# A change to a kernel

A Trainium2 kernel in raw Bass. Each change is traced through the code before it is run; then its result is given, and at the end why.

## The inputs

The reference program's inputs, by name, type and shape:

~~~text
x: float32 [4, 512, 288]
cond_1152: float32 [4, 288]
L0_cond_P: float32 [288, 64]
L0_cond_W: float32 [2016, 288]
L0_cond_b: float32 [2016]
L1_cond_W_qkv: float32 [288, 864]
L1_cond_b_qkv: float32 [864]
L1_cond_W_proj: float32 [288, 288]
L1_cond_b_proj: float32 [288]
L1_cond_W_fc1: float32 [288, 1152]
L1_cond_b_fc1: float32 [1152]
L1_cond_W_fc2: float32 [1152, 288]
L1_cond_b_fc2: float32 [288]
L1_cond_W_ada: float32 [288, 1728]
L1_cond_b_ada: float32 [1728]
L2_cond_w_qkv: float32 [288, 864]
L2_cond_b_qkv: float32 [864]
L2_cond_w_proj: float32 [288, 288]
L2_cond_b_proj: float32 [288]
L2_cond_qn_g: float32 [18]
L2_cond_qn_b: float32 [18]
L2_cond_kn_g: float32 [18]
L2_cond_kn_b: float32 [18]
L2_cond_w1: float32 [288, 1152]
L2_cond_b1: float32 [1152]
L2_cond_w2: float32 [1152, 288]
L2_cond_b2: float32 [288]
L2_cond_w_ada: float32 [288, 1728]
L2_cond_b_ada: float32 [1728]
L3_cond_w_adaln: float32 [288, 1728]
L3_cond_b_adaln: float32 [1728]
L3_cond_w_qkv: float32 [288, 864]
L3_cond_b_qkv: float32 [864]
L3_cond_w_proj: float32 [288, 288]
L3_cond_b_proj: float32 [288]
L3_cond_w_gate: float32 [288, 4]
L3_cond_w1: float32 [4, 288, 1152]
L3_cond_b1: float32 [4, 1152]
L3_cond_w2: float32 [4, 1152, 288]
L3_cond_b2: float32 [4, 288]
~~~

## The kernel

This version passes the check below. Parts that the changes do not touch are left out, as marked.

~~~python
from contextlib import ExitStack
import numpy as np
import concourse.bass as bass
from concourse import mybir
F32 = mybir.dt.float32
F32R = mybir.dt.float32r
ALU = mybir.AluOpType
ACT = mybir.ActivationFunctionType
AX = mybir.AxisListType.X
B, N, C = 4, 512, 288
H, HD = 16, 18
FF = 4 * C
D = 64
LAYERS = 3
EXPERTS = (1, 1, 4)
TT = N // 128
FT = FF // 128
NM = 3
MROWS = (126, 126, 36)
SCALE = float(HD) ** -0.5
LN_EPS, QK_EPS = 1e-6, 1e-5
VW = HD + 1
ORDER = [7 * m + j for j in range(7) for m in range(NM) if 7 * m + j < H]
START = [ORDER.index(j) for j in range(7)]
WIDTH = [len([m for m in range(NM) if 7 * m + j < H]) for j in range(7)]
# ... lines 26 to 29 left out
STEPS = 4 * B
SQUARINGS, DEGREE = 14, 6
ROUNDS = DEGREE - 1 + SQUARINGS
EBASE = [sum(EXPERTS[:l]) for l in range(LAYERS + 1)]
BANK = ("ln", "q", "k", "v", "qtok", "ktok", "max", "proj")
PLAIN = (
    [(2, "ln", 1, 2), (4, "q", 1, 0), (5, "q", 1, 1), (6, "q", 1, 2), (7, "k", 1, 0)],
    [(0, "k", 1, 1), (3, "k", 1, 2), (4, "proj", -1, 0), (6, "proj", -1, 1)],
    [(0, "proj", -1, 2), (2, "proj", -1, 3), (4, "v", 1, 0), (6, "v", 1, 1)] + [(4 + t, "stats", 2, t) for t in range(TT)],
    [(0, "v", 1, 2), (0, "mean", 2, 0), (2, "v", 1, 3), (2, "scale", 2, 0), (3, "scale", 2, 1), (4, "ln", 2, 0),
     (6, "ln", 2, 1)])
NORMED = (
    [(1, "kvar", 1, 1), (3, "ktok", 1, 2), (4, "q", 1, 0), (5, "kvar", 1, 2), (5, "ktok", 1, 3), (5, "q", 1, 1),
     (6, "q", 1, 2), (6, "proj", -1, 0), (7, "kvar", 1, 3), (7, "proj", -1, 1)],
    [(t, "stats", 2, t) for t in range(TT)] +
    [(0, "proj", -1, 2), (1, "k", 1, 0), (3, "k", 1, 1), (4, "k", 1, 2), (4, "proj", -1, 3), (4, "mean", 2, 0),
     (5, "v", 1, 0), (5, "v", 1, 1), (5, "scale", 2, 0), (6, "v", 1, 2), (6, "v", 1, 3), (6, "scale", 2, 1),
     (7, "ln", 2, 0)],
    [(0, "ln", 2, 1), (3, "ln", 2, 2), (4, "qtok", 2, 0), (5, "qvar", 2, 0), (6, "qtok", 2, 1), (7, "qvar", 2, 1)],
    [(0, "qtok", 2, 2), (2, "qvar", 2, 2), (3, "qtok", 2, 3), (5, "qvar", 2, 3), (5, "ktok", 2, 0), (7, "kvar", 2, 0),
     (7, "ktok", 2, 1)])
def plan(layer, s):
    b, g = divmod(s, 4)
# ... lines 53 to 71 stand in the diff
            if (kind, t) != ("k", 1):
                out.append((at, kind + "var", 1, t))
    return sorted(out, key=lambda x: x[0])
EPILOGUE = [("out", STEPS - 1, k) for k in range(4)] + [("proj", B - 1, t) for t in range(TT)]
def all_order(layer):
    seq = prologue(layer) + [x[1:] for x in warm_up(layer)]
    for s in range(STEPS):
        seq += [x[1:] for x in plan(layer, s)]
    return seq + EPILOGUE
def misc_order(layer):
    return [key for key in all_order(layer) if key[0] in BANK]
def norm_plan(layer, b, f):
    if f == 1 and EXPERTS[layer] > 1:
        return [("gate", b, 0)]
    if f >= 6 and b + 1 < B:
        return [("ln", b + 1, f - 6)]
    return []
def norm_order(layer):
    seq = [("ln", 0, c) for c in range(3)]
    for b in range(B):
        for f_ in range(FT):
            seq += norm_plan(layer, b, f_)
    return seq
def number(orders):
    out, n = [], 0
    for seq in orders:
        out.append({key: n + i for i, key in enumerate(seq)})
        n += len(seq)
    return out
def build(nc, a, out):
    with ExitStack() as ctx:
        def sb(name, shape, dt=F32, where=ctx):
            return where.enter_context(nc.sbuf_tensor(name, shape, dt))
        ps = ctx.enter_context(nc.psum_tensor("ps", [128, 8, 512], F32))
        gate_rows = nc.dram_tensor("gate_rows", (LAYERS, B, 2, C), F32).ap()
        X = sb("X", [128, B * TT, C])
        ident = sb("ident", [128, 128])
        ada = sb("ada", [128, LAYERS, 3, 4, B])
        stats = sb("stats", [128, TT, 6])
# ... lines 111 to 127 left out
        WA = sb("WA", [128, LAYERS, 3, 6 * C], F32, p0)
        bacol = sb("bacol", [128, LAYERS, 3, 4], F32, p0)
        barow = sb("barow", [B, LAYERS, 2, C], F32, p0)
        grow = sb("grow", [B, LAYERS, 2, C], F32, p0)
# ... lines 132 to 150 left out
        Q3 = sb("Q3", [100, H, N], F32R, pa)
        mrow = Q3[96:100, 0, :]
        K3 = sb("K3", [96, H, N], F32R, pa)
        stage = sb("stage", [126, 2, 2, NM, N], F32R, pa)
        Pr = sb("Pr", [128, 2, 4, N], F32, pa)
        V = sb("V", [128, 2, TT, 320], F32, pa)
        HQ = sb("HQ", [128, 5, N], F32R, pa)
        WQ = sb("WQ", [128, 5, 3 * C], F32R, pa)
# ... lines 159 to 164 left out
        qkcol = sb("qkcol", [126, 2, NM, 2], F32, pa)
# ... lines 166 to 172 left out
        RawQ = Pr[:, :, :, :].rearrange("p a h n -> p (a h n)")[:, 0:9 * C].rearrange("p (s n) -> p s n", s=3)
# ... lines 174 to 197 left out
        ada_in = [sem(f"ada_in{l}") for l in range(LAYERS)]
# ... lines 199 to 232 left out
        wq_in = sem("wq_in")
        wq_split = sem("wq_split")
        wp_in = sem("wp_in")
        gate_in = sem("gate_in")
# ... lines 237 to 239 left out
        misc_full = sem("misc_full")
        misc_free = sem("misc_free")
# ... lines 242 to 252 left out
        staged = sem("staged")
# ... lines 254 to 259 left out
        att_zero = sem("att_zero")
# ... lines 261 to 270 left out
        norm_full = sem("norm_full")
# ... lines 272 to 278 left out
        qk_in = [sem(f"qk_in{j}") for j in range(7)]
        MISC = number([misc_order(l) for l in range(LAYERS)])
        NORM = number([norm_order(l) for l in range(LAYERS)])
        held = []
        for l in range(LAYERS):
# ... lines 284 to 289 stand in the diff
            return steps[0]
        pool_steps = [0]
        def pool_step():
            pool_steps[0] += 1
            return pool_steps[0]
# ... lines 295 to 298 left out
        def parts(dst, c):
            if c < 2:
                return dst[:, c, :], dst[:, 2 + c, :], slice(0, 128)
            return dst[0:96, 4, :], dst[32:64, 4, :], slice(32, 64)
        def low_of(eng, kind, i, k, h):
            if kind == "ln":
                hi, lo, rows = parts(HQ, k)
                high = hi if k < 2 else HQ[32:64, 4, :]
                return eng.tensor_tensor(lo, act32[rows, h % 2, :], high.bitcast(F32), ALU.subtract)
# ... lines 308 to 313 stand in the diff
        @block.sync
        def _(sp):
            sp.dma_start(Psb[:, 0:2, :], a["P"][0:256, :].rearrange("(s p) d -> p s d", p=128)).then_inc(p_in, 16)
            sp.dma_start(Psb[0:32, 2, :], a["P"][256:C, :]).then_inc(p_in, 16)
            sp.dma_start(T[:, :], a["P"][0:D, :]).then_inc(p_in, 16)
# ... lines 319 to 326 left out
            for l in range(LAYERS):
# ... lines 328 to 330 left out
            sp.wait_ge(ada_ev, 5 * LAYERS)
            for l in range(LAYERS):
                sp.dma_start(gate_rows[l], grow[:, l, :, :]).then_inc(gate_out, 16)
            sp.wait_ge(gate_out, 16 * LAYERS)
            phase_end(sp)
            def load3(dst, src, landed):
                sp.dma_start(dst[:, 0:2, :], src[0:256, :].rearrange("(s p) n -> p s n", p=128)).then_inc(landed, 16)
                for r in range(3):
                    sp.dma_start(dst[32 * r:32 * r + 32, 2, :], src[256:C, :]).then_inc(landed, 16)
            def wide(src):
                return src.broadcast_to([128, C])
            for l in range(LAYERS):
                phase_begin(sp, 2 * l + 1)
                load3(RawQ, a["w_qkv"][l], wq_in)
                sp.dma_start(WP[:, :, :], a["w_proj"][l]).then_inc(wp_in, 16)
                sp.dma_start(qkcol[:, :, :, :], a["qkcol"][l]).then_inc(wp_in, 16)
                sp.dma_start(vrow[:, :], wide(a["vrow"][l:l + 1])).then_inc(wp_in, 16)
                sp.dma_start(prow[:, :], wide(a["prow"][l:l + 1])).then_inc(wp_in, 16)
                for i in range(2):
                    sp.dma_start(qkrow[:, i, :], wide(a["qkrow"][l, i:i + 1])).then_inc(wp_in, 16)
# ... lines 351 to 361 stand in the diff
                                stage[HD * j:HD * j + HD, qk, part, 0:WIDTH[j], :].bitcast(F32)).then_inc(qk_in[j], 16)
                def place_max(s):
                    sp.wait_ge(misc_free, MISC[l]["max", s, 0] + 1)
# ... lines 365 to 372 stand in the diff
                    b, g = divmod(s, 4)
                    if g == 0 and b > 0:
                        place(b, 5)
                        place(b, 6)
                    if s + 1 < STEPS:
                        place_max(s + 1)
                    if b + 1 < B:
                        if g == 1:
                            sp.wait_ge(staged, 6 * (4 * l + b + 2))
                            place(b + 1, 0)
                        if g == 2:
                            place(b + 1, 1)
                            place(b + 1, 2)
                        if g == 3:
                            place(b + 1, 3)
                            place(b + 1, 4)
                phase_end(sp)
                phase_begin(sp, 2 * l + 2)
                E = EXPERTS[l]
# ... lines 392 to 413 left out
            phase_begin(sp, 2 * LAYERS + 1)
# ... lines 415 to 425 left out
        def _(pool):
# ... lines 427 to 445 left out
            def norm_root(i):
                pool.wait_ge(var_ready, i + 1)
                pool.tensor_scalar(var4[:, :], mv[:, :, 1], LN_EPS, None, ALU.add).then_inc(pool_done, 1)
                pool.wait_ge(pool_done, pool_step())
                pool.tensor_tensor(rstd[:, :], var4[:, :], neghalf[:, 0:TT], ALU.pow).then_inc(rstd_ready, 1)
                pool.wait_ge(rstd_ready, i + 1)
# ... lines 452 to 467 left out
            def head_roots(qk, b, t):
# ... lines 469 to 475 left out
                    return
                pool.tensor_tensor(r, v, neghalf[:, :], ALU.pow).then_inc(pool_done, 1)
                pool.wait_ge(pool_done, pool_step())
                x = heads_of(qk)[:, t, :].rearrange("p (h e) -> p h e", e=HD)
                pool.tensor_tensor(x, x, per_head(r), ALU.mult).then_inc(qn_ready, 1)
# ... lines 481 to 487 stand in the diff
                pool.wait_ge(pool_done, pool_step())
                pool.memset(V[:, :, :, :], 1.0).then_inc(att_zero, 1)
# ... lines 490 to 496 stand in the diff
                            pool.wait_ge(act_split, 3 * (4 * l + b) + k + 1)
                        else:
                            pool.wait_ge(staged, 6 * (4 * l + b) + 3 * "qk".index(kind) + k + 1)
                    if kind in ("qtok", "ktok") and b > 0:
                        center("qk".index(kind[0]), b, k)
                    if kind in ("qvar", "kvar"):
                        head_roots("qk".index(kind[0]), b, k)
# ... lines 504 to 510 stand in the diff
                        pool.wait_ge(norm_free, NORM[l]["ln", b, c] + 1)
# ... lines 512 to 517 stand in the diff
            dve.memset(ps[0:D, 6, 0:B * D], 0.0).then_inc(skew_zero, 1)
            dve.wait_ge(p_in, 96)
            dve.wait_ge(consts, 5)
            dve.wait_ge(silu_exp, 1)
            dve.tensor_scalar(cexp[:, :, :], cexp[:, :, :], 1.0, None, ALU.add).then_inc(dve_done, 1)
            dve.wait_ge(dve_done, step())
# ... lines 524 to 580 left out
            def ada_add(l):
                dve.wait_ge(ada_mm, l + 1)
                dve.wait_ge(ada_b_in, 16 * (1 + LAYERS))
                n = 8 * B
                for rows, lo, hi in ((128, 0, 2), (96, 2, 3)):
                    dve.tensor_tensor(
                        ada[0:rows, l, lo:hi, :, :].rearrange("p c v b -> p (c v) b"),
                        ps[0:rows, 4, 4 * B * lo:4 * B * hi].rearrange("p (x b) -> p x b", b=B),
                        bacol[0:rows, l, lo:hi, :].rearrange("p c v -> p (c v)").unsqueeze(2).broadcast_to(
                            [rows, 4 * (hi - lo), B]), ALU.add).then_inc(ada_ev, 1)
                dve.wait_ge(ada_ev, 5 * l + 2)
                for rows, lo, hi in ((128, 0, 2), (96, 2, 3)):
                    for c in range(lo, hi):
                        x = ada[0:rows, l, c, 1::2, :]
                        ins = dve.tensor_scalar(x, x, 1.0, None, ALU.add)
                ins.then_inc(ada_ev, 1)
                for i, bank in ((0, 5), (1, 7)):
                    dve.tensor_tensor(grow[:, l, i, :], ps[0:B, bank, 0:C], barow[:, l, i, :], ALU.add).then_inc(ada_ev, 1)
            for j in range(D):
# ... lines 600 to 602 left out
                for at, kind, *args in BACKGROUND:
                    if kind == "turn" and j == at:
                        skew_add()
                    if kind == "turn" and j == at + 1:
                        skew_scale()
                    if kind == "ada" and at == j - 1:
# ... lines 609 to 625 left out
            def norm_stats(b, t):
                dve.bn_stats(stats[:, t, :], X[:, TT * b + t, :]).then_inc(dve_done, 1)
                step()
            def norm_mean():
                dve.wait_ge(dve_done, steps[0])
                for t in range(TT):
                    dve.bn_aggr(mv[:, t, :], stats[:, t, :]).then_inc(dve_done, 1)
                    step()
                dve.wait_ge(dve_done, steps[0])
                dve.tensor_copy(rowt0[:, 0:TT], mv[:, :, 0]).then_inc(var_ready, 1)
            def norm_scale(i, b, tiles):
                dve.wait_ge(rstd_ready, i + 1)
                for t in tiles:
                    dve.tensor_scalar(xn[:, t, 0:C], X[:, TT * b + t, :], mv[:, t, 0:1], rstd[:, t:t + 1],
                                      ALU.subtract, ALU.mult).then_inc(dve_done, 1)
                    step()
                dve.wait_ge(dve_done, steps[0])
                for r in range(2):
                    dve.tensor_copy(xn[:, tiles[0]:tiles[-1] + 1, C + 32 * r:C + 32 * r + 32],
                                    xn[:, tiles[0]:tiles[-1] + 1, C - 32:C]).then_inc(xn_ready, 1)
            def norm(i, b, free):
                for t in range(TT):
                    norm_stats(b, t)
                norm_mean()
                free()
                norm_scale(i, b, (0, 1))
                norm_scale(i, b, (2, 3))
            def split_weights(dst, src, c):
                if c < 2:
                    dve.tensor_copy(dst[:, c, :], src[:, :]).then_inc(dve_done, 1)
                    dve.wait_ge(dve_done, step())
                    return dve.tensor_tensor(dst[:, 2 + c, :], src[:, :], dst[:, c, :].bitcast(F32), ALU.subtract)
                dve.tensor_copy(dst[0:96, 4, :], src[0:96, :]).then_inc(dve_done, 1)
                dve.wait_ge(dve_done, step())
                return dve.tensor_tensor(dst[64:96, 4, :], src[64:96, :], dst[64:96, 4, :].bitcast(F32), ALU.subtract)
            for l in range(LAYERS):
                M, W = MISC[l], NORM[l]
# ... lines 663 to 665 left out
                def work(kind, i, k):
                    if kind == "max":
                        return
                    if kind == "stats":
                        norm_stats(i, k)
                        return
                    if kind == "mean":
                        norm_mean()
                        return
                    if kind == "scale":
                        if i > 0 and k == 0:
                            dve.wait_ge(misc_full, M["ln", i - 1, 2] + 1)
                        norm_scale(8 * l + i, i, (2 * k, 2 * k + 1))
                        return
                    if kind == "out":
                        if k == 0:
                            dve.wait_ge(av_done, 4 * (STEPS * l + i + 1))
                            if i > 0:
                                dve.wait_ge(ot_ready, STEPS * l + i)
                            dve.transpose(oTok[:, :, :].rearrange("p c e -> p (c e)"), ps[:, 6, :]).then_inc(o_out, 1)
                        elif k == 1:
                            dve.wait_ge(o_out, STEPS * l + i + 1)
                            dve.reciprocal(rsum[:, :], oTok[:, :, HD]).then_inc(o_rec, 1)
                        elif k == 2:
                            dve.wait_ge(o_rec, STEPS * l + i + 1)
                            dve.tensor_tensor(oTok[:, :, :], oTok[:, :, :],
                                              rsum[:, :].unsqueeze(2).broadcast_to([128, 16, 32]), ALU.mult).then_inc(o_mul, 1)
                        else:
                            dve.wait_ge(o_mul, STEPS * l + i + 1)
                            if i >= 5:
                                dve.wait_ge(misc_full, M["proj", (i - 5) // 4, TT - 1] + 1)
                            dve.transpose(oT[:, i % 5, :], oTok[:, :, :].rearrange("p c e -> p (c e)")).then_inc(ot_ready, 1)
                        return
                    if kind in ("qvar", "kvar"):
                        qk = "qk".index(kind[0])
# ... lines 701 to 716 left out
                        dve.tensor_reduce(qstat[:, 2, k, :], sq, AX, ALU.add).then_inc(qk_var, 1)
                        if i == 0:
                            for w in ([v - 1] if k > 0 else []) + ([v] if k == TT - 1 else []):
                                dve.wait_ge(qk_root, w + 1)
                                y = heads_of(qk)[:, w % TT, :].rearrange("p (h e) -> p h e", e=HD)
# ... lines 722 to 735 stand in the diff
                                dve.wait_ge(att_zero, 2 * (l + 1))
                            if i >= 2:
                                dve.wait_ge(av_done, 4 * (STEPS * l + 4 * (i - 1)))
                        dve.tensor_tensor(
                            V[:, i % 2, k, 0:H * VW].rearrange("p (h e) -> p h e", e=VW)[:, :, 0:HD],
                            bank[:, 0:C].rearrange("p (h e) -> p h e", e=HD),
                            vrow[:, :].rearrange("p (h e) -> p h e", e=HD), ALU.add).then_inc(misc_free, 1)
                    elif kind == "proj":
                        x = ptmp[:, :]
                        dve.wait_ge(dve_done, steps[0])
                        dve.tensor_tensor(x, bank[:, 0:C], prow[:, :], ALU.add).then_inc(misc_free, 1)
                        dve.wait_ge(misc_free, n + 1)
# ... lines 748 to 751 left out
                    elif kind in ("qtok", "ktok"):
                        qk = "qk".index(kind[0])
                        t = heads_of(qk)[:, k, :]
                        if k == 0 and i > 0:
                            dve.wait_ge(misc_full, M["qk"[qk], i - 1, NM - 1] + 1)
                        dve.tensor_tensor(t, bank[:, 0:C], qkrow[:, qk, :], ALU.add).then_inc(misc_free, 1)
                        dve.wait_ge(misc_free, n + 1)
                        dve.tensor_reduce(qstat[:, 0, k, :], t.rearrange("p (h e) -> p h e", e=HD),
                                          AX, ALU.add).then_inc(qk_sum, 1)
                def negmax_unit(s, i):
                    n = 16 * (STEPS * l + s) + i
                    if i == 0 and s >= 2:
                        dve.wait_ge(misc_full, M["max", s - 2, 0] + 1)
                    dve.wait_ge(a_full, n + 1)
                    dve.tensor_reduce(negmax[:, s % 2, i % 4, i // 4:i // 4 + 1], ps[:, 3 + n % 3, :],
# ... lines 767 to 779 stand in the diff
                            work(*key)
                    negmax_unit(i // 16, i % 16)
                for s in range(STEPS):
                    for u in range(8):
                        for at, *key in plan(l, s):
                            if at == u:
                                work(*key)
                        if s + 2 < STEPS:
                            negmax_unit(s + 2, 2 * u)
                            negmax_unit(s + 2, 2 * u + 1)
                for key in EPILOGUE:
                    work(*key)
                dve.wait_ge(dve_done, steps[0])
                phase_end(dve)
                phase_begin(dve, 2 * l + 2)
# ... lines 795 to 801 stand in the diff
                    k = (EBASE[l] + e) % 2
                    dve.wait_ge(w_raw[n % 2], raw_total(n))
                    src = raw[:, n % 2, :]
                    if e > 0:
                        dve.wait_ge(acc_full, 4 * B * (EBASE[l] + e - 1)) if e > 1 or l > 0 else None
# ... lines 807 to 824 left out
                def split_hidden(n):
                    dve.wait_ge(f_free, n + 1)
                    if n >= 3:
                        U, ft = divmod(n - 3, FT)
                        if ft < FT - 1:
                            dve.wait_ge(g_used, (FT - 1) * U + ft + 1)
# ... lines 831 to 854 left out
                def choose(b):
                    dve.wait_ge(norm_full, W["gate", b, 0] + 1)
                    dve.tensor_copy(lg[:, :, :], ps[:, 7, 0:4 * TT].rearrange("p (t e) -> p t e", e=4)).then_inc(norm_free, 1)
                    dve.wait_ge(norm_free, W["gate", b, 0] + 1)
# ... lines 859 to 867 left out
                    def w(i, j):
                        p = pairs.index((i, j))
# ... lines 870 to 893 left out
                def weigh(b):
                    dve.wait_ge(cw_exp, b + 1)
                    dve.tensor_tensor(tmp4[:, 1, :, :], tmp4[:, 1, :, :], chosen[:, :, :], ALU.mult).then_inc(dve_done, 1)
                    dve.wait_ge(dve_done, step())
                    dve.tensor_reduce(top[:, 0, :], tmp4[:, 1, :, :], AX, ALU.add).then_inc(dve_done, 1)
                    dve.wait_ge(dve_done, step())
                    dve.reciprocal(top[:, 1, :], top[:, 0, :]).then_inc(dve_done, 1)
                    dve.wait_ge(dve_done, step())
# ... lines 902 to 908 stand in the diff
                    piece(0, q)
                dve.wait_ge(wg_in, wg_in_total(l))
                if E > 1:
                    for c in range(3):
                        split_weights(Wg, rawg[:, c, :], c).then_inc(wg_split, 1)
                units = [(e, b) for e in range(E) for b in range(B)]
                for v, (e, b) in enumerate(units):
                    U = B * EBASE[l] + v
                    for ft in range(FT):
                        if e == 0:
                            if ft == 4 and b + 1 < B:
                                mlp_norm(b + 1)
                            for kind, i, c in norm_plan(l, b, ft):
                                if kind == "gate":
# ... lines 923 to 928 stand in the diff
                        if e + 1 < E and b > 0 and ft in (3, 6):
                            piece(e + 1, 2 * (b - 1) + (ft == 6))
                finish(B * EBASE[l] + len(units) - 1, *units[-1])
                phase_end(dve)
        @block.scalar
        def _(act):
            act.wait_ge(p_in, 96)
            act.activation(cexp[:, :, :], ccol[:, :, :], ACT.Exp, scale=-1.0).then_inc(silu_exp, 1)
            def xt_copy(b, c):
                n = 3 * b + c
                rows = 128 if c < 2 else 32
# ... lines 940 to 942 left out
                act.activation(XT[0:rows, c, :], ps[0:rows, 4, :], ACT.Copy).then_inc(xt_ev, 1)
# ... lines 944 to 946 left out
            def exp_copy(r):
                act.wait_ge(exp_mm, 2 * r + 2)
                k = 1.0 / (DEGREE - 1 - r) if r < DEGREE - 1 else 1.0
                act.activation(EF[:, (r + 1) % 2].rearrange("p x b j -> p (x b j)"), ps[0:D, 6, :],
                                               ACT.Copy, scale=k).then_inc(exp_ev, 1)
            for at, kind, *args in BACKGROUND:
# ... lines 953 to 968 left out
            def hold(where, l, key):
                h = HELD[(l, where, *key)]
                if h >= 2:
# ... lines 972 to 974 left out
                    elif pk[0] == "ln":
                        act.wait_ge(act_split, 3 * (4 * pl + pk[1]) + pk[2] + 1)
                    else:
                        act.wait_ge(staged, 6 * (4 * pl + pk[1]) + 3 * "qk".index(pk[0]) + pk[2] + 1)
                return act32[:, h % 2, :]
            for l in range(LAYERS):
                M, W = MISC[l], NORM[l]
                phase_begin(act, 2 * l + 1)
                act.wait_ge(wp_in, 96 * (l + 1))
                def work(kind, i, k):
                    n = M[kind, i, k]
                    if kind == "max":
                        act.wait_ge(misc_full, n + 1)
                        if STEPS * l + i > 0:
                            act.wait_ge(mrow_in, 64 * (STEPS * l + i))
                        act.activation(mrow, ps[0:4, 7, :], ACT.Copy).then_inc(misc_free, 1)
                    elif kind == "ln":
                        act.wait_ge(misc_full, n + 1)
                        rows = 128 if k < 2 else 96
                        if k == 0 and i > 0:
# ... lines 995 to 1002 stand in the diff
                        rows, qk = MROWS[k], "qk".index(kind)
                        if kind == "q" and k == 0 and i > 0:
                            for placed in qk_in:
# ... lines 1006 to 1013 stand in the diff
                    if n == 16 * STEPS * l:
                        act.wait_ge(wq_split, 3 * (l + 1))
                    act.wait_ge(b_full, n + 1)
                    if u % 4 == 0 and v >= 2:
                        act.wait_ge(av_done, v - 1)
                    act.activation(Pr[:, (u // 4) % 2, u % 4, :], ps[:, n % 3, :], ACT.Exp, scale=SCALE).then_inc(b_free, 1)
                for key in prologue(l) + [x[1:] for x in warm_up(l)]:
                    if key[0] in BANK:
                        work(*key)
                for s in range(STEPS):
                    for u in range(8):
                        for at, *key in plan(l, s):
                            if at == u and key[0] in BANK:
                                work(*key)
# ... lines 1028 to 1032 left out
                E = EXPERTS[l]
                gelu = ACT.Gelu if l == 1 else ACT.Gelu_apprx_tanh
                def take_norm(b, c):
                    rows = 128 if c < 2 else 96
                    act.wait_ge(norm_full, W["ln", b, c] + 1)
                    dst = hold("mlp", l, ("ln", b, c))
                    shift, scale = ada[0:rows, l, c, 2, b:b + 1], ada[0:rows, l, c, 3, b:b + 1]
                    act.activation(dst[0:rows, :], ps[0:rows, 7, :], ACT.Identity, bias=shift, scale=scale)
                    act.activation(parts(HM[:, b], c)[0], ps[0:rows, 7, :], ACT.Identity,
                                   bias=shift, scale=scale).then_inc(norm_free, 1)
                for c in range(3):
                    take_norm(0, c)
                for v in range(E * B):
                    e, b = divmod(v, B)
                    for ft in range(FT):
                        n = FT * (B * EBASE[l] + v) + ft
                        if e == 0:
                            for kind, i, c in norm_plan(l, b, ft):
                                if kind == "ln":
                                    take_norm(i, c)
                            if E > 1 and ft == 2:
# ... lines 1054 to 1058 left out
                        act.activation(g32[:, n % 2, :], ps[:, 4 + n % 3, :], gelu,
                                                       bias=b1col[:, e, ft:ft + 1]).then_inc(f_free, 1)
                phase_end(act)
        @block.tensor
        def _(pe):
# ... lines 1064 to 1099 left out
            def skew_columns(j0, j1):
# ... lines 1101 to 1104 left out
                for j in range(j0, j1):
                    at = j * (j - 1) // 2
                    for c in range(3):
                        ins = mm(o[0:j, :, j], Wsk[0:KD[c], c, at:at + j], csil[0:KD[c], c, :], start=c == 0, stop=c == 2)
# ... lines 1109 to 1115 left out
            def exp_half(r, x):
# ... lines 1117 to 1121 left out
                for b in range(B):
                    at = 256 * x + D * b
                    left = BB[:, 1 - x, b, :] if r < DEGREE - 1 else cur[:, 1 - x, b, :]
                    one = ident[0:D, 0:D] if r < DEGREE - 1 else ident2[:, :]
                    o = ps[0:D, 6, at:at + D]
# ... lines 1127 to 1129 left out
            def ada_products(l):
# ... lines 1131 to 1137 left out
                for c in range(3):
                    for v in range(4):
                        for r in range(1 if c < 2 else 3):
                            rows = 128 if c < 2 else 32
                            at = C * vec[v] + 128 * c
                            for k in range(3):
                                mm(ps[32 * r:32 * r + rows, 4, B * (4 * c + v):B * (4 * c + v) + B],
                                   WA[0:KD[k], l, k, at:at + rows], csil[0:KD[k], k, :], start=k == 0, stop=k == 2)
                for i, bank in ((0, 5), (1, 7)):
                    for k in range(3):
                        ins = mm(ps[0:B, bank, 0:C], csil[0:KD[k], k, :], WA[0:KD[k], l, k, C * (2 + 3 * i):C * (3 + 3 * i)],
# ... lines 1149 to 1153 left out
            for j in range(D):
                if j + 1 < D:
                    spread_gram(j + 1)
                for at, kind, *args in BACKGROUND:
                    if at == j:
                        background[kind](*args)
                spread_top(j)
            for at, kind, *args in BACKGROUND:
                if at >= D:
# ... lines 1163 to 1171 left out
            pe.wait_ge(ada_ev, 5 * LAYERS)
# ... lines 1173 to 1189 left out
                    ins = mm(o, lhs(w, h, KROWS[w]), rhs(w, h, KROWS[w]), start=p == 0, stop=p == 6)
                return ins
            for l in range(LAYERS):
                M, W = MISC[l], NORM[l]
                phase_begin(pe, 2 * l + 1)
# ... lines 1195 to 1203 stand in the diff
                        for t in range(TT):
                            ins = pe.transpose(bank[0:rows, 128 * t:128 * t + 128], xn[:, t, 128 * k:128 * k + rows], ident[:, :])
                    elif kind in ("q", "k") and l == 1:
                        qk = "qk".index(kind)
                        pe.wait_ge(qn_ready, 2 * TT * i + TT * (qk + 1))
                        src = rowt if qk else QN
                        for t in range(TT):
                            ins = pe.transpose(bank[0:MROWS[k], 128 * t:128 * t + 128], src[:, t, 126 * k:126 * k + MROWS[k]],
                                               ident[:, :])
                    elif kind in ("q", "k"):
                        pe.wait_ge(act_split, 3 * (4 * l + i) + 3)
                        pe.wait_ge(wq_split, 3 * (l + 1))
                        at = C * "qk".index(kind) + 126 * k
                        ins = seven(bank[0:MROWS[k], :], lambda w, h, r: WQ[0:r, w, at:at + MROWS[k]],
                                    lambda w, h, r: HQ[0:r, h, :])
                    elif kind in ("v", "qtok", "ktok"):
                        pe.wait_ge(act_split, 3 * (4 * l + i) + 3)
                        pe.wait_ge(wq_split, 3 * (l + 1))
                        at = C * "qkv".index(kind[0])
                        ins = seven(bank[:, 0:C], lambda w, h, r: HQ[0:r, h, 128 * k:128 * k + 128],
                                    lambda w, h, r: WQ[0:r, w, at:at + C])
                    elif kind == "max":
                        pe.wait_ge(a_free, 16 * (STEPS * l + i + 1))
                        for t in range(TT):
                            ins = pe.transpose(bank[0:4, 128 * t:128 * t + 128], negmax[:, i % 2, t, :], ident[:, :])
                    elif kind == "proj":
                        pe.wait_ge(ot_ready, STEPS * l + 4 * i + 4)
                        for g in range(4):
                            ins = mm(bank[:, 0:C], oT[:, (4 * i + g) % 5, 128 * k:128 * k + 128], WP[:, g, :],
                                     start=g == 0, stop=g == 3)
                    ins.then_inc(misc_full, 1)
                def query_scores(s, i):
                    n = 16 * (STEPS * l + s) + i
# ... lines 1237 to 1242 left out
                    mm(ps[:, 3 + n % 3, :], Q3[0:QK_ROWS, h, 128 * t:128 * t + 128], K3[0:QK_ROWS, h, :],
                                       start=True, stop=True).then_inc(a_full, 1)
                def key_scores(s, u):
                    n = 16 * (STEPS * l + s) + u
                    if u == 0:
                        pe.wait_ge(mrow_in, 64 * (STEPS * l + s + 1))
# ... lines 1249 to 1251 left out
                    mm(ps[:, n % 3, :], K3[0:QROW + 1, h, 128 * t:128 * t + 128], Q3[0:QROW + 1, h, :],
                       start=True, stop=True).then_inc(b_full, 1)
                def values(s, t):
                    n = STEPS * l + s
                    pe.wait_ge(b_free, 16 * n + 4 * t + 4)
                    if t == 0:
                        pe.wait_ge(misc_free, M["v", s // 4, TT - 1] + 1)
                        if n > 0:
                            pe.wait_ge(o_out, n)
                    for i in range(4):
                        at = VW * (4 * (s % 4) + i)
                        ins = mm(ps[32 * i:32 * i + 32, 6, :], V[:, s // 4 % 2, t, at:at + 32], Pr[:, t % 2, i, :],
                                 start=t == 0, stop=t == TT - 1)
                    ins.then_inc(av_done, 1)
                for key in prologue(l):
                    if key[0] in BANK:
                        work(*key)
                for i in range(32):
                    for at, *key in warm_up(l):
                        if at == i and key[0] in BANK:
                            work(*key)
                    query_scores(i // 16, i % 16)
                for s in range(STEPS):
                    for u in range(8):
                        for at, *key in plan(l, s):
                            if at == u and key[0] in BANK:
                                work(*key)
                        for i in (2 * u, 2 * u + 1):
                            key_scores(s, i)
                            if s + 2 < STEPS:
# ... lines 1282 to 1286 left out
                values(STEPS - 1, TT - 1)
                for key in EPILOGUE:
                    if key[0] in BANK:
                        work(*key)
                phase_end(pe)
                phase_begin(pe, 2 * l + 2)
                E = EXPERTS[l]
                def norm_work(kind, b, c):
                    n = W[kind, b, c]
                    if n > 0:
                        pe.wait_ge(norm_free, n)
                    if kind == "ln":
                        pe.wait_ge(xn_ready, 4 * (8 * l + 4 + b + 1))
                        rows = 128 if c < 2 else 96
                        for t in range(TT):
                            ins = pe.transpose(ps[0:rows, 7, 128 * t:128 * t + 128], xn[:, t, 128 * c:128 * c + rows], ident[:, :])
# ... lines 1303 to 1308 left out
                    ins.then_inc(norm_full, 1)
                def hidden(e, b, ft):
                    n, k = FT * (B * (EBASE[l] + e) + b) + ft, (EBASE[l] + e) % 2
                    if ft == 0:
# ... lines 1313 to 1316 left out
                    seven(ps[:, 4 + n % 3, :], lambda w, h, r: W1[0:r, k, w, 128 * ft:128 * ft + 128],
                                          lambda w, h, r: HM[0:r, b, h, :]).then_inc(f_full, 1)
                def back(e, b, ft):
                    U, k = B * (EBASE[l] + e) + b, (EBASE[l] + e) % 2
                    n = FT * U + ft
                    pe.wait_ge(g_ready, 2 * (n + 1))
                    if ft == 0:
                        pe.wait_ge(w_split, 12 * (EBASE[l] + e) + 12)
                    for t in range(TT):
                        if ft == 0 and U > 0:
                            pe.wait_ge(acc_free, TT * (U - 1) + t + 1)
                        for p, (x, w) in enumerate(((0, 0), (1, 0), (0, 1))):
                            ins = mm(ps[:, t, 0:C], G[:, n % 3, x, 128 * t:128 * t + 128], W2[:, k, w, ft, :],
                                     start=ft == 0 and p == 0, stop=ft == FT - 1 and p == 2)
                        if ft == FT - 1:
                            ins.then_inc(acc_full, 1)
                    if ft < FT - 1:
                        ins.then_inc(g_used, 1)
                for c in range(3):
                    norm_work("ln", 0, c)
                tiles = [(e, b, ft) for e in range(E) for b in range(B) for ft in range(FT)]
                for v, (e, b, ft) in enumerate(tiles):
                    if e == 0:
                        for key in norm_plan(l, b, ft):
                            norm_work(*key)
                    hidden(e, b, ft)
# ... lines 1343 to 1347 left out
BACKGROUND = sorted(
# ... lines 1349 to 1352 left out
    [(36 + 10 * l, "ada", l) for l in range(LAYERS)], key=lambda x: x[0])
_INS = (["x", "P", "PT", "Wsk", "bsk", "cond", "ada_bcol", "ada_brow", "ada_w", "w_qkv", "w_proj", "qkcol", "vrow",
         "prow", "qkrow", "w_gate"] + [f"{n}_{l}" for l in range(LAYERS) for n in ("w1", "b1", "w2", "b2")])
def layout(inputs):
# ... lines 1357 to 1372 left out
    for c, rows in enumerate((128, 128, 32)):
        o["cond"][:rows, c, :] = g["cond_1152"].T[128 * c:128 * c + rows]
    heads = np.array([HD * h + d for h in ORDER for d in range(HD)])
    o["ada_bcol"] = np.zeros((128, LAYERS, 3, 4), f32)
    o["ada_brow"] = np.zeros((LAYERS, 2, C), f32)
    o["ada_w"] = np.zeros((LAYERS, C, 6 * C), f32)
    o["w_qkv"] = np.zeros((LAYERS, C, 3 * C), f32)
# ... lines 1380 to 1384 left out
    for l in range(LAYERS):
# ... lines 1386 to 1401 left out
        for qk in range(2):
# ... lines 1403 to 1410 left out
        E = EXPERTS[l]
# ... lines 1412 to 1428 left out
~~~

## The check

Each version is built for the chip and then run in the instruction-level simulator with its race detector on. The run must end, and the outputs must be finite and agree with the reference within bounds. A version can fail by a data race, a semaphore race, a deadlock, NaN or inf, wrong values, a read of memory that it has not written, or a refusal by the build. The simulator fills memory that was never written with NaN and refuses most reads of bytes that still belong to an earlier tile.

## Change 1, to the kernel above

~~~diff
--- before.py
+++ after.py
@@ -53,19 +53,26 @@
     out = [(1, "max", s + 1, 0)] if s + 1 < STEPS else []
     if s > 0:
         out += [(u, "out", s - 1, k) for k, u in enumerate((1, 2, 2, 3))]
+    if s == STEPS - 2:
+        out += [(2 * t, "stats2", 0, t) for t in range(TT)]
+    if s == STEPS - 1:
+        out += [(0, "mean2", 0, 0), (4, "scale2", 0, 0), (5, "scale2", 0, 1)]
     out += [(u, kind, b + d, k) for u, kind, d, k in (NORMED if layer == 1 else PLAIN)[g] if 0 <= b + d < B]
     return sorted(out, key=lambda x: x[0])
 def prologue(layer):
-    out = [("stats", 0, t) for t in range(TT)] + [("mean", 0, 0), ("scale", 0, 0), ("scale", 0, 1)]
-    out += [("ln", 0, c) for c in range(3)]
+    def norm(b):
+        return [("stats", b, t) for t in range(TT)] + [("mean", b, 0), ("scale", b, 0), ("scale", b, 1)]
+    out = (norm(0) if layer == 0 else []) + [("split", 0, 0)] + [("ln", 0, c) for c in range(3)] + [("zero", 0, 0)]
     if layer == 1:
         out += [(qk + kind, 0, t) for qk in "qk" for t in range(TT) for kind in ("tok", "var")]
-    return out + [(qk, 0, i) for qk in "qk" for i in range(NM)]
+    else:
+        out += norm(1)
+    out += [(qk, 0, i) for qk in "qk" for i in range(NM)] + [("v", 0, t) for t in range(TT)]
+    return out + (norm(1) if layer == 1 else [])
 def warm_up(layer):
-    out = [(17, "max", 0, 0)] + [(2 * t, "v", 0, t) for t in range(TT)] + [(t, "stats", 1, t) for t in range(TT)]
-    out += [(4, "mean", 1, 0), (6, "scale", 1, 0), (7, "scale", 1, 1)] + [(8 + 2 * c, "ln", 1, c) for c in range(3 if layer == 1 else 2)]
+    out = [(17, "max", 0, 0)] + [(2 + 2 * c, "ln", 1, c) for c in range(3 if layer == 1 else 2)]
     if layer == 1:
-        at = 14
+        at = 9
         for kind, t in [("q", t) for t in range(TT)] + [("k", 0), ("k", 1)]:
             out.append((at, kind + "tok", 1, t))
             at += 3
@@ -284,6 +291,9 @@
             held += [(l, "att", *k) for k in misc_order(l) if k[0] in ("ln", "q", "k")]
             held += [(l, "mlp", *k) for k in norm_order(l) if k[0] == "ln"]
         HELD = {k: i for i, k in enumerate(held)}
+        def shared(l, key):
+            first = [k for k in prologue(l) if k[0] in BANK]
+            return 6 if tuple(key) in first and first.index(tuple(key)) % 2 else 7
         steps = [0]
         def step():
             steps[0] += 1
@@ -308,6 +318,8 @@
             rows, qk = MROWS[k], "qk".index(kind)
             return eng.tensor_tensor(stage[0:rows, qk, 1, k, :], act32[0:rows, h % 2, :],
                                      stage[0:rows, qk, 0, k, :].bitcast(F32), ALU.subtract)
+        def low_engine(l, kind, i):
+            return "vector" if l == 1 or (kind == "ln" and i == 0) else "pool"
         def bc3(ap, n):
             return ap.unsqueeze(1).broadcast_to([ap.shape[0], n, ap.shape[1]])
         block = ctx.enter_context(nc.Block())
@@ -351,11 +363,12 @@
                 for b in range(B):
                     sp.dma_start(gbc[:, b, :], wide(gate_rows[l, b, 0:1, :])).then_inc(gate_in, 16)
                 sp.wait_ge(att_zero, 2 * (l + 1))
-                def place(b, j):
+                def place(b, j, which=(0, 1)):
                     if b > 0:
                         g = (START[j] + WIDTH[j] - 1) // 4
                         sp.wait_ge(b_full, 16 * (STEPS * l + 4 * (b - 1) + g + 1))
-                    for qk, dst in ((0, Q3), (1, K3)):
+                    for qk in which:
+                        dst = (Q3, K3)[qk]
                         for r, part in ((QR0, 0), (QR1, 1 - qk), (QR2, qk)):
                             sp.dma_start(
                                 dst[r:r + HD, START[j]:START[j] + WIDTH[j], :].bitcast(F32),
@@ -365,8 +378,13 @@
                     for i in range(4):
                         sp.dma_start(
                             Q3[QROW:QROW + 1, 4 * (s % 4) + i, :].bitcast(F32), Q3[96 + i:97 + i, 0, :].bitcast(F32)).then_inc(mrow_in, 16)
+                sp.wait_ge(staged, 6 * 4 * l + 3)
+                for j in range(2):
+                    place(0, j, (0,))
                 sp.wait_ge(staged, 6 * (4 * l + 1))
-                for j in range(7):
+                for j in range(2):
+                    place(0, j, (1,))
+                for j in range(2, 7):
                     place(0, j)
                 place_max(0)
                 for s in range(STEPS):
@@ -481,7 +499,8 @@
                 pool.wait_ge(qn_ready, n + 1)
             for l in range(LAYERS):
                 phase_begin(pool, 2 * l + 1)
-                norm_root(8 * l)
+                if l == 0:
+                    norm_root(8 * l)
                 pool.memset(K3[0:64, :, :].bitcast(F32), 0.0).then_inc(pool_done, 1)
                 pool.wait_ge(pool_done, pool_step())
                 pool.memset(K3[64:96, :, :].bitcast(F32), 1.0).then_inc(pool_done, 1)
@@ -490,7 +509,9 @@
                 for kind, b, k in all_order(l):
                     if kind == "mean" and b > 0:
                         norm_root(8 * l + b)
-                    if kind in ("ln", "q", "k") and l != 1:
+                    if kind == "mean2":
+                        norm_root(8 * l + 4)
+                    if kind in ("ln", "q", "k") and low_engine(l, kind, b) == "pool":
                         pool.wait_ge(misc_free, MISC[l][kind, b, k] + 1)
                         low_of(pool, kind, b, k, HELD[l, "att", kind, b, k]).then_inc(act_split if kind == "ln" else staged, 1)
                         if kind == "ln":
@@ -504,7 +525,8 @@
                 phase_end(pool)
                 phase_begin(pool, 2 * l + 2)
                 for b in range(B):
-                    norm_root(8 * l + 4 + b)
+                    if b > 0:
+                        norm_root(8 * l + 4 + b)
                     for c in range(3):
                         hi, lo, rows = parts(HM[:, b], c)
                         high = hi if c < 2 else HM[32:64, b, 4, :]
@@ -512,6 +534,8 @@
                         pool.tensor_tensor(lo, act32[rows, HELD[l, "mlp", "ln", b, c] % 2, :], high.bitcast(F32),
                                            ALU.subtract).then_inc(hm_ready, 1)
                         pool.wait_ge(hm_ready, 3 * (4 * l + b) + c + 1)
+                if l + 1 < LAYERS:
+                    norm_root(8 * (l + 1))
                 phase_end(pool)
         @block.vector
         def _(dve):
@@ -722,14 +746,35 @@
                                 dve.tensor_tensor(y, y, qstat[:, 3, w % TT, :].unsqueeze(2).broadcast_to([128, H, HD]),
                                                   ALU.mult).then_inc(qn_ready, 1)
                         return
+                    if kind == "split":
+                        dve.wait_ge(wq_in, 64 * (l + 1))
+                        for c in range(3):
+                            split_weights(WQ, RawQ[:, c, :], c).then_inc(wq_split, 1)
+                        return
+                    if kind == "zero":
+                        dve.memset(Q3[0:96, :, :].bitcast(F32), 0.0).then_inc(att_zero, 1)
+                        dve.wait_ge(wp_in, 96 * (l + 1))
+                        dve.wait_ge(gate_in, 16 * B * (l + 1))
+                        return
+                    if kind == "stats2":
+                        norm_stats(0, k)
+                        return
+                    if kind == "mean2":
+                        norm_mean()
+                        return
+                    if kind == "scale2":
+                        if k == 0:
+                            dve.wait_ge(misc_full, M["ln", B - 1, 2] + 1)
+                        norm_scale(8 * l + 4, 0, (2 * k, 2 * k + 1))
+                        return
                     n = M[kind, i, k]
                     if kind in ("ln", "q", "k"):
-                        if l == 1:
+                        if low_engine(l, kind, i) == "vector":
                             dve.wait_ge(misc_free, n + 1)
                             low_of(dve, kind, i, k, HELD[l, "att", kind, i, k]).then_inc(act_split if kind == "ln" else staged, 1)
                         return
                     dve.wait_ge(misc_full, n + 1)
-                    bank = ps[:, 7, :]
+                    bank = ps[:, shared(l, (kind, i, k)), :]
                     if kind == "v":
                         if k == 0:
                             if i == 0:
@@ -767,13 +812,6 @@
                                                       AX, ALU.max, negate=True).then_inc(a_free, 1)
                 for key in prologue(l):
                     work(*key)
-                    if key == ("scale", 0, 1):
-                        dve.wait_ge(wq_in, 64 * (l + 1))
-                        for c in range(3):
-                            split_weights(WQ, RawQ[:, c, :], c).then_inc(wq_split, 1)
-                        dve.wait_ge(wp_in, 96 * (l + 1))
-                        dve.wait_ge(gate_in, 16 * B * (l + 1))
-                        dve.memset(Q3[0:96, :, :].bitcast(F32), 0.0).then_inc(att_zero, 1)
                 for i in range(32):
                     for at, *key in warm_up(l):
                         if at == i:
@@ -795,7 +833,7 @@
                 E = EXPERTS[l]
                 def mlp_norm(b):
                     def free():
-                        dve.wait_ge((norm_full if b else misc_full), (W["ln", b - 1, 2] if b else M["ln", B - 1, 2]) + 1)
+                        dve.wait_ge(norm_full, W["ln", b - 1, 2] + 1)
                     norm(8 * l + 4 + b, b, free)
                 def piece(e, q):
                     n = 6 * (EBASE[l] + e) + q
@@ -902,7 +940,6 @@
                     dve.tensor_tensor(cw[:, b, :, :], tmp4[:, 1, :, :],
                                             top[:, 1, :].unsqueeze(2).broadcast_to([128, TT, 4]), ALU.mult).then_inc(dve_done, 1)
                     dve.wait_ge(dve_done, step())
-                mlp_norm(0)
                 for q in range(3):
                     piece(0, q)
                 for q in range(3, 6):
@@ -923,6 +960,8 @@
                                     choose(i)
                             if E > 1 and ft == 3:
                                 weigh(b)
+                        if v == len(units) - 1 and ft == 5 and l + 1 < LAYERS:
+                            norm(8 * (l + 1), 0, lambda: dve.wait_ge(norm_full, W["ln", B - 1, 2] + 1))
                         split_hidden(FT * U + ft)
                         if ft == 1 and v > 0:
                             finish(U - 1, *units[v - 1])
@@ -995,8 +1034,8 @@
                             act.wait_ge(misc_full, M["v", i - 1, TT - 1] + 1)
                         shift, scale = ada[0:rows, l, k, 0, i:i + 1], ada[0:rows, l, k, 1, i:i + 1]
                         dst = hold("att", l, (kind, i, k))
-                        act.activation(dst[0:rows, :], ps[0:rows, 7, :], ACT.Identity, bias=shift, scale=scale)
-                        act.activation(parts(HQ, k)[0], ps[0:rows, 7, :], ACT.Identity,
+                        act.activation(dst[0:rows, :], ps[0:rows, shared(l, (kind, i, k)), :], ACT.Identity, bias=shift, scale=scale)
+                        act.activation(parts(HQ, k)[0], ps[0:rows, shared(l, (kind, i, k)), :], ACT.Identity,
                                        bias=shift, scale=scale).then_inc(misc_free, 1)
                     elif kind in ("q", "k"):
                         act.wait_ge(misc_full, n + 1)
@@ -1006,8 +1045,8 @@
                                 act.wait_ge(placed, 96 * (4 * l + i))
                         dst = hold("att", l, (kind, i, k))
                         bias, scale = qkcol[0:rows, qk, k, 1:2], qkcol[0:rows, qk, k, 0:1] if l == 1 else 1.0
-                        act.activation(dst[0:rows, :], ps[0:rows, 7, :], ACT.Identity, bias=bias, scale=scale)
-                        act.activation(stage[0:rows, qk, 0, k, :], ps[0:rows, 7, :], ACT.Identity,
+                        act.activation(dst[0:rows, :], ps[0:rows, shared(l, (kind, i, k)), :], ACT.Identity, bias=bias, scale=scale)
+                        act.activation(stage[0:rows, qk, 0, k, :], ps[0:rows, shared(l, (kind, i, k)), :], ACT.Identity,
                                        bias=bias, scale=scale).then_inc(misc_free, 1)
                 def exp_unit(s, u):
                     n, v = 16 * (STEPS * l + s) + u, 4 * (STEPS * l + s) + u // 4
@@ -1195,9 +1234,10 @@
                 pe.wait_ge(wp_in, 96 * (l + 1))
                 def work(kind, i, k):
                     n = M[kind, i, k]
+                    place = [k_ for k_ in prologue(l) if k_[0] in BANK].index((kind, i, k)) if (kind, i, k) in prologue(l) else 0
                     if n > 0:
-                        pe.wait_ge(misc_free, n)
-                    bank = ps[:, 7, :]
+                        pe.wait_ge(misc_free, n - 1 if place > 0 else n)
+                    bank = ps[:, shared(l, (kind, i, k)), :]
                     if kind == "ln":
                         pe.wait_ge(xn_ready, 4 * (8 * l + i + 1))
                         rows = 128 if k < 2 else 96
~~~

### Trace

1. The hunks in order.
 - plan: adds "stats2", "mean2" and "scale2" in the last two steps.
 - prologue and warm_up: reorder; "split" and "zero" become keys, norm(1) and the four "v" items join the prologue, and norm(0) stays for layer 0 only.
 - shared: assigns PSUM bank 6 or 7 to prologue items.
 - low_engine: moves the low part of ln of batch 0 to Vector.
 - sp: place gains `which`, and q of heads 0 and 1 is placed after half of `staged`.
 - pool: norm_root moves (0 only in layer 0, 8l+4 at "mean2", 8(l+1) at the end of the MLP phase).
 - dve: handlers for the new kinds; bank through shared; the inline split and memset leave the prologue loop; mlp_norm(0) goes; norm(8(l+1), 0) comes in the last unit at ft 5.
 - act: bank through shared.
 - pe: bank through shared, and `misc_free` is waited to n - 1 for prologue items past the first.

2. Numbers of the norms. Pool's norm_root(i) and Vector's var_ready must count alike. Layer 0 gives 0 in the prologue, 1 in the prologue, 2 and 3 in the plan, 4 at "mean2", 5 to 7 in the MLP, then 8 at its end. Vector's order is the same: mean 0, 1, 2, 3, mean2, mlp_norm(1..3), norm(8). Both sides skip norm(0) when l > 0. The last layer guards both with `l + 1 < LAYERS`. The counts agree, and no engine waits for a root that never comes.

3. xn across the moved norms. scale2 waits `misc_full` to M["ln", 3, 2] + 1, so the transposes of batch 3 have read xn. The norm at the MLP's end waits norm_full for ln of batch 3, chunk 2. norm_plan issues it at b = 2, f = 8, before unit 3, so that wait ends. In layer 0, scale of batch 1 waits `misc_full` for ln 0, chunk 2, whose producer needs xn_ready 4 only, given by scale 0. No cycle here.

4. X of batch 0 in the early norm. With E = 1 the last unit is v = 3; batch 0's finish ran at v = 1, ft 1. With E = 4 the last unit is (3, 3), and finish of (3, 0) ran two units earlier. The values are final in program order; the lines inside finish are left out, so its completion waits are not seen.

5. Split and zero. wq_in waits 64(l+1) before `split_weights`, and PE's q waits wq_split 3(l+1). "zero" still precedes the first place, since sp waits att_zero 2(l+1). Pool's V memset supplies the other count. The waits on wp_in and gate_in moved with it and still come before the first v. Closed by those waits.

6. Placement in halves. `staged` for layer 0: q gives 1, 2, 3 and k gives 4, 5, 6, from Pool in order. place(0, 0, (0,)) after 3 reads only stage[.., 0, ..]. Per j there are still 6 transfers, 96 on qk_in[j]. The total that ACT awaits is unchanged.

7. Bank 6 against the attention output. values writes ps[.., 6, ..] and at t = 0 waits `misc_free` to M["v", s // 4, 3] + 1. In layer 0 the prologue's bank items are ln 0-2, q 3-5, k 6-8, v 9-12. v of tiles 0 and 2 (indices 9, 11) use bank 6, and index 12 uses 7. A count of 13 can only be reached when all of them are freed, since "max" is issued later under a full `n`. That access closes.

8. The new depth of two. PE runs
   `pe.wait_ge(misc_free, n - 1 if place > 0 else n)`.
 First trips: ln 1 (n = 1) waits 0 and takes bank 6; ln 2 (n = 2) waits 1 and reuses bank 7, which ln 0 freed. All frees up to index 8 come from ACT's `.then_inc(misc_free, 1)`, in ACT's FIFO order, so a count of m means items 0 to m-1. For ACT-only stretches n - 1 is exactly the item two back. Sound so far.

9. Question: what happens where the freeing engine changes? In layer 0, k chunk 2 is n = 8 (bank 7, freed by ACT) and v tile 0 is n = 9 (bank 6, freed by Vector's add into V, `.then_inc(misc_free, 1)`). PE issues v 0 after `misc_free` >= 8, which shows k chunk 1 freed and nothing about k chunk 2. So both items are in flight. Vector's v 0 waits `misc_full` 10 (PE only) and att_zero. Does Vector wait for k chunk 2 otherwise? Its ("k", 0, 2) entry runs
   `if low_engine(l, kind, i) == "vector":`
 and in layer 0 that returns "pool" for k, so Vector simply returns. norm(1) stands before q and does not wait on it either. Nothing orders the two increments.

10. Consequences. PE's v 1 is n = 10 and waits `misc_free` >= 9. The ninth increment may be ACT's for k 2 or Vector's for v 0. If it is Vector's, PE writes bank 7 while ACT still reads k 2 from it. Likewise Pool's low part of k 2 waits `MISC[l][kind, b, k] + 1`, which is 9; Vector's increment can satisfy it before ACT has written `act32` and `stage`. The old text waited for n, so one item alone was in flight and increments from the two engines were ordered through PE. The relaxed count removed that. Layer 2 has the same prologue.

11. Could layer 1 escape? There k's low part is on Vector, so Vector waits for k 2 before v 0, and that boundary closes. But ktok tile 3 (Vector) is followed by q chunk 0 (ACT). PE's q 0 needs `misc_free` through ktok 2 and qn_ready TT, which the q tokens supply, not ktok 3. After its add Vector runs `dve.wait_ge(misc_free, n + 1)` before the reduce; ACT's q 0 free can fill that count. A second instance of the same fault, met later.
 ln 2 to qtok 0 in layer 1 is covered, since Vector waits for ln 2's free before its low part.

12. `act_split` changing hands: ln of batch 0 is counted by Vector to 3 and ln of batch 1 by Pool. PE reaches the latter only after q of batch 0, which waits act_split 3. Ordered, in contrast to step 9.

13. Weighing. Fault ranked first: `misc_free` in layer 0's prologue, at the waits for 9, incremented by ACT and Vector with no order between them. It exists on every schedule as an ambiguous count; the clash on bank 7 or on stage is its possible effect, so a data race is the second reading. The builder would not object and no cycle shows, and values may well be right in simulated timing. The forecast is that the race detector rejects the semaphore `misc_free` first.

Verdict before the run: it fails with a semaphore race (chance of passing: 8 in 100).

### Result

The version failed with a semaphore race.

~~~text
SemaphoreRace: PE (I-13407) waits for semaphore $149 misc_free >= 9, which can be met by Activation (I-8923) (incremented it to 9) and also by DVE (I-3616) (incremented it to 10): on hardware the wait may pass after either.
~~~

## Trying a fix

Steps 9 to 11 found it: $149 `misc_free` >= 9 is PE's wait before v 1, I-8923 is likely Activation's free of k 2, and I-3616 DVE's of v 0. Only PE can order both consumers everywhere, so it must wait for n wherever the freeing engine changes.

~~~diff
--- before.py
+++ after.py
@@ -1235,7 +1235,10 @@
                 def work(kind, i, k):
                     n = M[kind, i, k]
-                    place = [k_ for k_ in prologue(l) if k_[0] in BANK].index((kind, i, k)) if (kind, i, k) in prologue(l) else 0
+                    first = [k_ for k_ in prologue(l) if k_[0] in BANK]
+                    place = first.index((kind, i, k)) if (kind, i, k) in first else 0
+                    by_act = ("ln", "q", "k")
+                    paired = place > 0 and (kind in by_act) == (first[place - 1][0] in by_act)
                     if n > 0:
-                        pe.wait_ge(misc_free, n - 1 if place > 0 else n)
+                        pe.wait_ge(misc_free, n - 1 if paired else n)
                     bank = ps[:, shared(l, (kind, i, k)), :]
                     if kind == "ln":
~~~

Each change of freeing engine, ln 2 to qtok 0, ktok 3 to q 0 and k 2 to v 0, now has a full wait, so the new engine's increment follows all counted ones through `misc_full`. Within a stretch one engine frees in order. Pool's and Vector's waits close too. The awaited frees need nothing from the item held back, so no cycle shows. The main risk is a second fault in left-out lines of the moved norms, such as `finish` or buffer lifetimes. Chance of passing: 77 in 100.

The patched version passed the check.

The run confirms that full waits at the changes of freeing engine pass the check (not run on a chip). The patch cures the fault and keeps the overlap elsewhere. "Only PE can order both consumers everywhere" is false: DVE before v 0, or Activation before q 0, could itself wait for `misc_free` >= n. It gives up k 2 beside v 0, in layer 1 too, where Vector's wait for k 2 already ordered them. Step 11's ktok 3 is mended also, not tested alone.

## Why change 1 failed

By the check's rule, an increment that a wait does not count must be ordered after that wait, or after the increments it counts. The kernel before the change met this with `pe.wait_ge(misc_free, n)`, which kept one bank item in flight.

A chip could go wrong here (not run): if DVE's increment comes first, v 1 can be written into bank 7 while Activation reads k 2, the TensorE-write against ScalarE-read bank collision of the Trainium skill's PSUM page.

The trace in hindsight. Steps 9 and 10 decide the case, and their account of the unordered increments holds: step 10 names the exact wait and both sources.

One false statement is step 1's "q of heads 0 and 1 is placed". `place` takes a row group j; WIDTH[0] and WIDTH[1] are 3, so j = 0 and 1 carry six heads. Another is step 10's "Layer 2 has the same prologue": `norm(0) if layer == 0` leaves norm(0) out there, though the bank items are the same. The verdict rests on neither. Step 7 gives "max" as the later item that keeps 13 unambiguous; the next item in layer 0 is ln 1 chunk 0 (n = 13, from `warm_up`), which also waits for a full n, so its conclusion stands.

Step 11's second instance, ktok 3 then q 0 in layer 1, follows from the printed code but no run shows it; in the patched version `paired` is false there and q 0 waits for n. Step 10's Pool wait for 9 is likewise not named by the message. Step 4 left finish's inner waits open, on left-out lines; the passing run reports no fault there.

To carry over. When a wait on a shared counting semaphore is relaxed so that two items are in flight, list which engine increments for each adjacent pair, and check that, where the engine changes, the increment that the wait does not count is ordered after the wait or after the increments that it counts.
